# A change to a kernel

A Trainium2 kernel in raw Bass. Each change is traced through the code before it is run; then its result is given, and at the end why.

## The inputs

From the reference program:

~~~python
kernel_name = 'mk_vit_tower_cls_d1_tok_img256_r4_ca5121'
~~~

The reference program's inputs, by name, type and shape:

~~~text
x: float32 [128, 64, 64, 3]
cls_tok: float32 [1, 1, 64]
L0_tok_fc0_w: float32 [3, 32]
L0_tok_fc0_b: float32 [32]
L0_tok_sw0: float32 [32, 32, 20, 20]
L0_tok_cw0: float32 [32, 32]
L0_tok_cb0: float32 [32]
L0_tok_sw1: float32 [32, 32, 20, 20]
L0_tok_cw1: float32 [32, 32]
L0_tok_cb1: float32 [32]
L0_tok_sw2: float32 [32, 32, 20, 20]
L0_tok_cw2: float32 [32, 32]
L0_tok_cb2: float32 [32]
L0_tok_sw3: float32 [32, 32, 20, 20]
L0_tok_cw3: float32 [32, 32]
L0_tok_cb3: float32 [32]
L0_tok_fc1_w: float32 [32, 64]
L0_tok_fc1_b: float32 [64]
L0_tok_fc2_w: float32 [64, 1]
L0_tok_fc2_b: float32 [1]
L0_attn_in_w: float32 [64, 64]
L0_attn_in_b: float32 [64]
L0_attn_ln_g: float32 [64]
L0_attn_ln_b: float32 [64]
L0_attn_inproj_w: float32 [256, 64]
L0_attn_conv_w: float32 [128, 4]
L0_attn_conv_b: float32 [128]
L0_attn_xproj_w: float32 [48, 128]
L0_attn_dtproj_w: float32 [128, 16]
L0_attn_dtproj_b: float32 [128]
L0_attn_A_log: float32 [128, 16]
L0_attn_Dp: float32 [128]
L0_attn_outproj_w: float32 [64, 128]
L0_attn_out_w: float32 [64, 64]
L0_attn_out_b: float32 [64]
L0_attn_oln_g: float32 [64]
L0_attn_oln_b: float32 [64]
L0_ffn_gate_w: float32 [64, 16]
L0_ffn_gate_b: float32 [16]
L0_ffn_w1: float32 [16, 64, 128]
L0_ffn_b1: float32 [16, 128]
L0_ffn_w2: float32 [16, 128, 64]
L0_ffn_b2: float32 [16, 64]
L0_ffn_gamma: float32 [64]
L0_ffn_beta: float32 [64]
~~~

## The kernel

This version passes the check below. Parts that the changes do not touch are left out, as marked.

~~~python
import numpy as np
from contextlib import ExitStack
import concourse.bass as bass
from concourse import mybir
F32 = mybir.dt.float32
ACT = mybir.ActivationFunctionType
ALU = mybir.AluOpType
P = 128
B, H, W, CH, CIN = 128, 64, 64, 32, 3
M = 20
KR = 2 * M
CHUNK = 16
GI = 4
NG = CHUNK // GI
NCHUNK = B // CHUNK
LAYERS = 4
NB = 8
BC = 512
J = 4
KG = M // J
GX = NB * BC
DFT_N = 96
MIX_N = 2 * CHUNK
MIX_K = M // 2
FWD_C = [(0, 5), (5, 10), (10, 15), (15, 20), (20, 26), (26, CH)]
FC1 = 64
HALF = 64
# ... lines 28 to 60 left out
def fno_program(nc, t, nchunk=NCHUNK):
    ctx = ExitStack()
    with ctx:
        def sb(name, shape):
            return ctx.enter_context(nc.sbuf_tensor(name, shape, F32))
        def sem(name):
            return ctx.enter_context(nc.semaphore(name))
# ... lines 68 to 73 left out
        fc0_rhs = sb("fc0_rhs", [P, CH * 16])
# ... lines 75 to 79 left out
        fc1_bias = sb("fc1_bias", [P, 1])
        fc2_lhs = sb("fc2_lhs", [P, NB // 2, CH])
        fc2_bias = sb("fc2_bias", [P, 1])
        coords = sb("coords", [P, NB // 2 * P])
        mix_w = sb("mix_w", [P, KG * M, HALF])
        S = sb("S", [P, 2, KG, CHUNK, HALF])
        D = sb("D", [P, CH, 2 * HALF])
        V = sb("V", [P, P, CH])
        x_T = sb("x_T", [P, CH, P])
        x_X = sb("x_X", [P, NG, GX])
        Y = sb("Y", [P, 2 * KR, CH])
        y_flat = Y[:, :, :].rearrange("p k c -> p (k c)")
        rows_out = y_flat[:, 0:NG * BC].rearrange("p (g n) -> p g n", g=NG)
        N_G1 = 8
        g1 = x_T[:, :, :].rearrange("p c n -> p (c n)").rearrange("p (a n) -> p a n", a=N_G1)
        ev = [ctx.enter_context(nc.psum_tensor(f"ev{i}", [P, BC], F32)) for i in range(4)]
        ga = [ctx.enter_context(nc.psum_tensor(f"ga{i}", [P, BC], F32)) for i in range(4)]
        N_EV, N_GA = len(ev), len(ga)
        cleared = sem("cleared")
        const_in = sem("const_in")
        bias_ready = sem("bias_ready")
        coords_in = sem("coords_in")
        mixw_in = sem("mixw_in")
        ev_ready = sem("ev_ready")
        ev_taken = sem("ev_taken")
        ga_ready = sem("ga_ready")
        ga_taken = sem("ga_taken")
        g1_used = sem("g1_used")
        wait_passed = sem("fno_wait_passed")
        pool_passed = sem("pool_passed")
        x_written = sem("x_written")
        xt_ready = sem("xt_ready")
        rows_ready = sem("rows_ready")
        stored = sem("stored")
        TURN_D, INV_T, TURN_X, FWD_W, FWD_H, MIX_T = 5, 8, 8, len(FWD_C), 2, KG * M // MIX_K
        MIX_PAIRED = MIX_T // KG * (KG - 1)
        TURN_V = TURN_S = TURN_X // 2
        INV_V = INV_S = INV_T // 2
        EV_FIRST = NG * (TURN_V + FWD_W + FWD_H)
        EV_MID = MIX_T + NG * (TURN_D + INV_V + TURN_V + FWD_W + FWD_H)
        EV_LAST = MIX_T + NG * (TURN_D + INV_V + TURN_V + 1)
        EV_CHUNK = EV_FIRST + (LAYERS - 1) * EV_MID + EV_LAST
        GA_FIRST = NG * (NB + TURN_S)
        GA_MID = NG * (NB + TURN_S + INV_S)
        G1_T = 16
        GA_LAST = NG * (NB + TURN_S + INV_S + G1_T)
        GA_CHUNK = GA_FIRST + (LAYERS - 1) * GA_MID + GA_LAST
        XT_CHUNK = LAYERS * NG * NB
        def xt_done(kind, chunk, layer):
            return chunk * XT_CHUNK + (0 if kind == "first" else layer * (NG * NB) + NG * NB)
        def phases(eng, run):
            def chunk_phases(chunk):
                ev_c, ga_c = chunk * EV_CHUNK, chunk * GA_CHUNK
                run("first", chunk, ev_c, ga_c, None)
                with eng.Fori(0, LAYERS - 1) as layer:
                    run("mid", chunk, ev_c + layer * EV_MID + EV_FIRST, ga_c + layer * GA_MID + GA_FIRST, layer)
                run("last", chunk, ev_c + (EV_FIRST + (LAYERS - 1) * EV_MID), ga_c + (GA_FIRST + (LAYERS - 1) * GA_MID), LAYERS - 1)
            with eng.Fori(0, nchunk) as chunk:
                chunk_phases(chunk)
# ... lines 139 to 145 left out
        def _(pool):
            for tile in zeroed:
                pool.memset(tile, 0.0).then_inc(cleared, 1)
            pool.memset(coords[:, :], 1.0).then_inc(cleared, 1)
            def run(kind, chunk, ev0, ga0, layer):
                if kind == "last":
                    return
                done = xt_done(kind, chunk, layer)
                for g in range(NG):
                    for i in range(NB):
                        bc, h0 = i % 2, 16 * (i // 2)
                        pool.wait_ge(x_written, done + NB * g + i + 1)
                        pool.nop().then_inc(pool_passed, 1)
                        blocks = x_X[:, g, 2 * BC * (i // 2):2 * BC * (i // 2) + 2 * BC]
                        pool.tensor_copy(x_T[:, :, H * bc + h0:H * bc + h0 + 16].rearrange("p c (s n) -> p c s n", n=2),
                                         blocks.rearrange("p (s a n c) -> p a c s n", s=8, a=2, n=2)[:, bc])\
                            .then_inc(xt_ready, 1)
            phases(pool, run)
# ... lines 164 to 185 left out
        def _(sp):
            sp.wait_ge(cleared, len(zeroed) + 1)
            sp.nop().then_inc(stored, 16)
            def load_coords(chunk, g):
                rows = t["coords"][bass.ds(chunk * NG + g, 1), :, :].rearrange("a p n -> (a p) n")
                for bc in range(2):
                    sp.dma_start(coords[HALF * bc:HALF * bc + 48, :], rows[:, BC * bc:BC * bc + BC])\
                        .then_inc(coords_in, 16)
            def load_mix(l):
                for j in range(J):
                    j2 = j % 2
                    sp.dma_start(mix_w[CH * j:CH * j + CH, :, CH * j2:CH * j2 + CH], t["sw"][l * J + j])\
                        .then_inc(mixw_in, 16)
            load_coords(0, 0)
            with nc.allow_non_contiguous_dma(reason="small weights, once"):
                for dst, src in once:
                    sp.dma_start(dst, src).then_inc(const_in, 16)
            load_mix(0)
            def chunk_loads(chunk, more):
                for g in range(1, NG):
                    sp.wait_ge(ga_taken, chunk * GA_CHUNK + (g - 1) * (NB + TURN_S) + NB + 1)
                    load_coords(chunk, g)
                if more:
                    sp.wait_ge(ga_taken, chunk * GA_CHUNK + (NG - 1) * (NB + TURN_S) + NB + 1)
                    load_coords(chunk + 1, 0)
                for l in range(1, LAYERS):
                    sp.wait_ge(ev_taken, chunk * EV_CHUNK + EV_FIRST + (l - 1) * EV_MID + MIX_T + 1)
                    load_mix(l)
                if more:
                    sp.wait_ge(ev_taken, chunk * EV_CHUNK + EV_FIRST + (LAYERS - 1) * EV_MID + MIX_T + 1)
                    load_mix(0)
                for g in range(NG):
                    sp.wait_ge(rows_ready, chunk * NG + g + 2)
                    rows = t["maps"][bass.ds(chunk * NG + g, 1), :, :].rearrange("a p n -> (a p n)")
                    rows = rows.rearrange("(b a i q n w) -> a n i q b w", b=2, a=2, i=NB, q=4, n=2)
                    for q in range(J):
                        sp.dma_start(rows[q // 2, q % 2], rows_out[CH * q:CH * q + NB, g, :]
                                     .rearrange("i (q b w) -> i q b w", q=4, b=2)).then_inc(stored, 16)
            if nchunk > 1:
                with sp.Fori(0, nchunk - 1) as chunk:
                    chunk_loads(chunk, True)
            chunk_loads(nchunk - 1, False)
            sp.wait_ge(stored, 16 * J * nchunk * NG + 16)
        @block.tensor
        def _(pe):
            pe.nop().then_inc(g1_used, 1)
            pe.wait_ge(const_in, 16 * len(once))
            pe.wait_ge(bias_ready, 1)
            def run(kind, chunk, ev0, ga0, layer):
                n = {"ev": 0, "ga": 0}
                def ev_tile():
                    i = n["ev"]
                    pe.wait_ge(ev_taken, ev0 + max(i - N_EV + 1, 0) + 1)
                    n["ev"] += 1
                    return ev[i % N_EV]
                def ga_tile():
                    i = n["ga"]
                    pe.wait_ge(ga_taken, ga0 + max(i - N_GA + 1, 0) + 1)
                    n["ga"] += 1
                    return ga[i % N_GA]
                def ev_pair():
                    i = n["ev"]
                    pe.wait_ge(ev_taken, ev0 + max(i - N_EV + 2, 0) + 1)
                    n["ev"] += 2
                    passed()
                    return [ev[i % N_EV], ev[(i + 1) % N_EV]]
                def ga_pair():
                    i = n["ga"]
                    pe.wait_ge(ga_taken, ga0 + max(i - N_GA + 2, 0) + 1)
                    n["ga"] += 2
                    passed()
                    return [ga[i % N_GA], ga[(i + 1) % N_GA]]
                def passed():
                    pe.nop().then_inc(wait_passed, 1)
                def mix():
                    if kind == "last":
                        pe.wait_ge(mixw_in, (chunk * LAYERS + LAYERS) * (16 * J))
                    else:
                        pe.wait_ge(mixw_in, (chunk * LAYERS + layer + 1) * (16 * J))
                    for i in range(0, MIX_PAIRED, 2):
                        pair = ev_pair()
                        p, k0 = i // 4, i // 2 % 2 * MIX_K
                        for k in range(MIX_K):
                            for jj, ps in enumerate(pair):
                                row = slice(HALF * jj, HALF * jj + HALF)
                                for cc in range(2):
                                    kg = 2 * p + (jj ^ cc)
                                    last = pe.matmul(ps[HALF * cc:HALF * cc + HALF, MIX_N * k:MIX_N * k + MIX_N],
                                                     mix_w[row, kg * M + k0 + k, :],
                                                     S[row, 0, kg, :, 2 * (k0 + k):2 * (k0 + k) + 2],
                                                     start=True, stop=True)
                                if k == MIX_K - 1:
                                    last.then_inc(ev_ready, 1)
                            if i == 0 and k == 0:
                                pe.matmul(pair[0][:, 0:MIX_N], ident[0:CH, :], dc_bias[:, bass.ds(layer, 1), :]
                                          .rearrange("p a b -> p (a b)"), start=False, stop=True,
                                          skip_group_check=True)
                    for i in range(MIX_PAIRED, MIX_T):
                        ps = ev_tile()
                        passed()
                        k0 = (i - MIX_PAIRED) * MIX_K
                        for k in range(MIX_K):
                            for jj in range(2):
                                h = slice(HALF * jj, HALF * jj + HALF)
                                last = pe.matmul(ps[h, MIX_N * k:MIX_N * k + MIX_N], mix_w[h, (KG - 1) * M + k0 + k, :],
                                                 S[h, 0, KG - 1, :, 2 * (k0 + k):2 * (k0 + k) + 2], start=True, stop=True)
                        last.then_inc(ev_ready, 1)
                def turn_d(g):
                    for i in range(TURN_D):
                        ps = ev_tile()
                        for s in range(4):
                            u = 4 * i + s
                            bc, r, kg = u // (2 * KG), (u // KG) % 2, u % KG
                            b0 = g * GI + 2 * bc
                            rows = S[:, r, kg, b0:b0 + 2, :].rearrange("p b k -> p (b k)")
                            last = pe.transpose(ps[:, P * s:P * s + P], rows, ident)
                        last.then_inc(ev_ready, 1)
                    return n["ev"]
                def inverse_h(d_at):
                    pe.wait_ge(ev_taken, ev0 + d_at + 1)
                    for i in range(INV_T):
                        ps = ga_tile() if i % 2 else ev_tile()
                        for s in range(4):
                            last = pe.matmul(ps[0:HALF + KR, P * s:P * s + P], D[0:HALF + KR, 4 * i + s, 0:HALF + KR],
                                             inv_h[0:HALF + KR, :], start=True, stop=True)
                        last.then_inc(ga_ready if i % 2 else ev_ready, 1)
                    return n["ev"], n["ga"]
                def project_coords(g):
                    pe.wait_ge(coords_in, (chunk * NG + g + 1) * 32)
                    for i in range(NB // 2):
                        for bc, ps in enumerate(ga_pair()):
                            r = HALF * bc
                            pe.matmul(ps[:, :], coords[r:r + 49, P * i:P * i + P], fc0_rhs[r:r + 49, :],
                                      start=True, stop=True).then_inc(ga_ready, 1)
                def inverse_w_and_pointwise(g, v_at):
                    pe.wait_ge(ev_taken, ev0 + v_at[0] + 1)
                    pe.wait_ge(ga_taken, ga0 + v_at[1] + 1)
                    for i in range(NB // 2):
                        pair = ga_pair()
                        for bp in range(2):
                            for bc, ps in enumerate(pair):
                                r, n0 = HALF * bc, H * bp + 16 * i
                                pe.matmul(ps[HALF * bp:HALF * bp + HALF, :], inv_w[r:r + KR, :],
                                          V[r:r + KR, n0:n0 + 16, :].rearrange("p n c -> p (n c)"),
                                          start=True, stop=True)
                        for s in range(8):
                            for bc, ps in enumerate(pair):
                                r = HALF * bc
                                for bp in range(2):
                                    col = (8 * i + s) * P + HALF * bp
                                    last = pe.matmul(ps[HALF * bp:HALF * bp + HALF, HALF * s:HALF * s + HALF],
                                                     x_X[r:r + HALF, g, col:col + HALF], pw_rhs[r:r + HALF, :],
                                                     start=False, stop=True, skip_group_check=True)
                                if s == 7:
                                    last.then_inc(ga_ready, 1)
                def turn_x(g):
                    written = n["ga"] - NB
                    for i in range(TURN_X):
                        pe.wait_ge(ga_taken, ga0 + written + 2 * (i // 2) + 3)
                        passed()
                        ps = ga_tile() if i % 2 else ev_tile()
                        for q in range(4):
                            col = (4 * i + q) * P
                            last = pe.transpose(ps[:, P * q:P * q + P], x_X[:, g, col:col + P], ident)
                        last.then_inc(ga_ready if i % 2 else ev_ready, 1)
                    return n["ev"], n["ga"]
                def forward_w(g):
                    pe.wait_ge(xt_ready, xt_done(kind, chunk, layer) + NB * g + NB)
                    for c0, c1 in FWD_C:
                        ps = ev_tile()
                        passed()
                        for c in range(c0, c1):
                            col = 2 * KR * (c - c0)
                            for bc in range(2):
                                last = pe.matmul(ps[HALF * bc:HALF * bc + HALF, col:col + 2 * KR],
                                                 x_T[:, c, HALF * bc:HALF * bc + HALF], fwd_w[:, 0:2 * KR],
                                                 start=True, stop=True)
                        last.then_inc(ev_ready, 1)
                    return n["ev"]
                def forward_h(y_at):
                    pe.wait_ge(ev_taken, ev0 + y_at + 1)
                    for bp in range(2):
                        ps = ev_tile()
                        passed()
                        for kg in range(KG):
                            col = 2 * KR * kg
                            for r in range(2):
                                for jj in range(2):
                                    k0 = KR * bp + M * r + J * kg + 2 * jj
                                    last = pe.matmul(ps[HALF * jj:HALF * jj + HALF, col:col + 2 * KR],
                                                     Y[:, k0:k0 + 2, :].rearrange("p j c -> p (j c)"),
                                                     fwd_h[r][:, 0:2 * KR], start=r == 0, stop=r == 1)
                        last.then_inc(ev_ready, 1)
                def head(g, x_at, d_at):
                    gelu_at = []
                    v_at = None
                    def fc2(i):
                        pe.wait_ge(ga_taken, ga0 + gelu_at[i] + 1)
                        passed()
                        for q in range(J):
                            last = pe.matmul(fc2_ps[CH * q:CH * q + CH, :], fc2_lhs[:, i, :],
                                             g1[:, (J * i + q) % N_G1, :], start=i == 0, stop=i == NB // 2 - 1)
                        last.then_inc(g1_used if i < NB // 2 - 1 else ev_ready, 1)
                    for i in range(NB // 2):
                        pe.wait_ge(ev_taken, ev0 + x_at[0] - TURN_V + i + 2)
                        pe.wait_ge(ga_taken, ga0 + x_at[1] - TURN_S + i + 2)
                        passed()
                        for q in range(J):
                            ps = ga_tile()
                            passed()
                            r = CH * q
                            for half in range(2):
                                col = BC * (2 * i + half)
                                last = pe.matmul(ps[FC1 * half:FC1 * half + FC1, :], fc1_w[r:r + CH, :],
                                                 x_X[r:r + CH, g, col:col + BC], start=True, stop=True)
                            last.then_inc(ga_ready, 1)
                        gelu_at.append(n["ga"])
                        if i == 0:
                            if d_at is not None:
                                v_at = inverse_h(d_at)
                            fc2_ps = ev_tile()
                            passed()
                        else:
                            fc2(i - 1)
                    fc2(NB // 2 - 1)
                    return v_at
                v_at = None
                if kind != "first":
                    mix()
                    pe.wait_ge(ev_taken, ev0 + MIX_T + 1)
                    v_at = inverse_h(turn_d(0))
                for g in range(NG):
                    if kind == "first":
                        project_coords(g)
                    else:
                        inverse_w_and_pointwise(g, v_at)
                    x_at = turn_x(g)
                    more = kind != "first" and g + 1 < NG
                    if more:
                        d_at = turn_d(g + 1)
                    if kind == "last":
                        v_at = head(g, x_at, d_at if more else None)
                        continue
                    y_at = forward_w(g)
                    if more:
                        v_at = inverse_h(d_at)
# ... lines 432 to 434 left out
        def _(dve):
# ... lines 436 to 439 left out
            last.then_inc(bias_ready, 1)
            dve.nop().then_inc(ev_taken, 1)
            dve.nop().then_inc(rows_ready, 1)
            def run(kind, chunk, ev0, ga0, layer):
                n = {"ev": 0}
                def ev_tile():
                    i = n["ev"]
                    dve.wait_ge(ev_ready, ev0 + i + 1)
                    n["ev"] += 1
                    return ev[i % N_EV]
                def take(dst, src):
                    dve.tensor_copy(dst, src).then_inc(ev_taken, 1)
                def mix():
                    for i in range(MIX_T):
                        if i < MIX_PAIRED and i % 2 == 0:
                            dve.wait_ge(ev_ready, ev0 + i + 2)
                        ps = ev_tile()
                        if i == 0:
                            dve.tensor_copy(pw_rhs[:, :], pw_all[:, bass.ds(layer, 1), :].rearrange("p a n -> p (a n)"))
                        if i < MIX_PAIRED:
                            kg, k0 = 2 * (i // 4) + i % 2, i // 2 % 2 * MIX_K
                        else:
                            kg, k0 = KG - 1, (i - MIX_PAIRED) * MIX_K
                        z = ps[:, 0:MIX_K * MIX_N].rearrange("p (k b r) -> p b k r", k=MIX_K, r=2)
                        s = S[:, :, kg, :, 2 * k0:2 * (k0 + MIX_K)].rearrange("p s b (k r) -> p s b k r", r=2)
                        dve.tensor_scalar(s[:, 1, :, :, 1], z[:, :, :, 0], -1.0, None, ALU.mult)
                        dve.tensor_copy(s[:, 1, :, :, 0], z[:, :, :, 1])
                        take(s[:, 0], z)
                def turn_d():
                    for i in range(TURN_D):
                        bank = ev_tile()[:, :]
                        u = 4 * i
                        if u == 2 * KG - 2:
                            d = D[:, :, J * u:J * u + HALF].rearrange("p c (b k) -> p c b k", b=2)[:, :, :, 0:8]
                            take(d, bank.rearrange("p (b k c) -> p c b k", b=2, c=CH))
                        else:
                            k0 = HALF * (u // (2 * KG)) + J * (u % (2 * KG))
                            take(D[:, :, k0:k0 + 16], bank.rearrange("p (k c) -> p c k", c=CH))
                def inverse_h():
                    for i in range(0, INV_T, 2):
                        take(V[0:HALF + KR, :, 4 * i:4 * i + 4],
                             ev_tile()[0:HALF + KR, :].rearrange("p (c n) -> p n c", n=P))
                def turn_x(g):
                    for i in range(0, TURN_X, 2):
                        if kind != "last":
                            dve.wait_ge(xt_ready, xt_done(kind, chunk, layer) + NB * g + 2 * (i // 2) + 2)
                        take(x_X[:, g, BC * i:BC * i + BC], ev_tile()[:, :])
                def forward_w():
                    for c0, c1 in FWD_C:
                        take(Y[:, :, c0:c1],
                             ev_tile()[:, 0:2 * KR * (c1 - c0)].rearrange("p (c k) -> p k c", k=2 * KR))
                def forward_h(g):
                    for bp in range(2):
                        b0 = g * GI + bp
                        take(S[:, 0, :, b0:b0 + 3:2, 0:KR],
                             ev_tile()[:, 0:2 * KG * KR].rearrange("p (g b k) -> p g b k", b=2, g=KG))
                def maps(g):
                    dve.tensor_scalar(rows_out[:, g, :], ev_tile()[:, :], fc2_bias[:, :], None, ALU.add)\
                        .then_inc(ev_taken, 1)
                    dve.wait_ge(ev_taken, ev0 + n["ev"] + 1)
                    dve.nop().then_inc(rows_ready, 1)
                if kind != "first":
                    mix()
                    turn_d()
                    inverse_h()
                else:
                    dve.wait_ge(stored, chunk * (16 * J * NG) + 16)
                for g in range(NG):
                    turn_x(g)
# ... lines 509 to 511 left out
                    if kind != "last":
                        forward_w()
                    if more:
                        inverse_h()
                    if kind != "last":
                        forward_h(g)
                    if kind == "last":
# ... lines 519 to 521 left out
        def _(act):
            act.wait_ge(const_in, 16 * len(once))
            act.nop().then_inc(ga_taken, 1)
            def run(kind, chunk, ev0, ga0, layer):
                n = 0
                def inverse_h():
                    m = n
                    for i in range(1, INV_T, 2):
                        act.wait_ge(ga_ready, ga0 + m + 1)
                        act.activation(V[0:HALF + KR, :, 4 * i:4 * i + 4],
                                       ga[m % N_GA][0:HALF + KR, :].rearrange("p (c n) -> p n c", n=P), ACT.Copy)\
                            .then_inc(ga_taken, 1)
                        m += 1
                    return m
                if kind != "first":
                    n = inverse_h()
                for g in range(NG):
                    for i in range(NB):
                        act.wait_ge(ga_ready, ga0 + n - i + 2 * (i // 2) + 2)
                        f = ACT.Copy if kind == "first" else ACT.Gelu
                        bc, h0 = i % 2, 16 * (i // 2)
                        blocks = x_X[:, g, 2 * BC * (i // 2):2 * BC * (i // 2) + 2 * BC]
                        x_new = act.activation(blocks.rearrange("p (s a n) -> p s a n", s=8, a=2)[:, :, bc, :],
                                               ga[n % N_GA][:, :].rearrange("p (s n) -> p s n", s=8), f)
                        x_new.then_inc(ga_taken, 1)
                        if kind != "last":
                            act.wait_ge(ga_taken, ga0 + n + 2)
                            act.nop().then_inc(x_written, 1)
                        n += 1
                    for i in range(1, TURN_X, 2):
                        if kind != "last":
                            act.wait_ge(xt_ready, xt_done(kind, chunk, layer) + NB * g + 2 * (i // 2) + 2)
                        act.wait_ge(ga_ready, ga0 + n + 1)
                        act.activation(x_X[:, g, BC * i:BC * i + BC], ga[n % N_GA][:, :], ACT.Copy)\
                            .then_inc(ga_taken, 1)
                        n += 1
                    if kind == "mid" and g + 1 < NG:
                        n = inverse_h()
                    if kind == "last":
                        for m in range(G1_T):
                            if m == J and g + 1 < NG:
                                n = inverse_h()
                            act.wait_ge(ga_ready, ga0 + n + 1)
                            if m // J == 1:
                                act.wait_ge(rows_ready, chunk * NG + g + 1)
                            else:
                                act.wait_ge(g1_used, chunk * (NG * (J - 1)) + (J - 1) * g + max(m // J - 1, 0) + 1)
                            act.activation(g1[:, m % N_G1, :], ga[n % N_GA][:, :], ACT.Gelu, bias=fc1_bias[:, :])\
                                .then_inc(ga_taken, 1)
                            n += 1
            phases(act, run)
DM, DI, DS, DTR, DC, WS = 64, 128, 16, 16, 4, 32
SEQ = H + 1
BLK = 2048
HB = BLK // 2
NBLK = B * H // BLK
TAIL = B
NTOK = B * SEQ
NE, FF = 16, 128
EPS = 1e-5
BF16 = mybir.dt.bfloat16
U32 = mybir.dt.uint32
def token_program(nc, t):
    ctx = ExitStack()
    with ctx:
        def sb(name, shape, dt=F32):
            return ctx.enter_context(nc.sbuf_tensor(name, shape, dt))
        padded = []
        table = {}
        def sem(name, per_block=0):
            table[name] = (ctx.enter_context(nc.semaphore(name)), per_block)
            return name
        loads = []
        def load(name, shape, src):
            tile = sb(name, shape)
            loads.append((tile, src))
            return tile
        def twice(name, cols, src):
            tile = sb(name, [P, cols])
            for hf in range(2):
                loads.append((tile[DM * hf:DM * hf + DM, :], src))
            return tile
        def diagonal(name, rows, cols, src):
            tile = sb(name, [2 * rows, 2 * cols])
            padded.append(tile[:, :])
            for hf in range(2):
                loads.append((tile[rows * hf:rows * hf + rows, cols * hf:cols * hf + cols], src))
            return tile
        def column(name, n, src):
            return load(name, [n, 1], src.rearrange("(p a) -> p a", a=1))
        def columns(name, src):
            return twice(name, 1, src.rearrange("(p a) -> p a", a=1))
# ... lines 614 to 627 left out
        A = load("A", [DI, DS], t["A_log"])
# ... lines 629 to 644 left out
        NT = HB // P
# ... lines 646 to 669 left out
        psA = ctx.enter_context(nc.psum_tensor("psA", [P, BLK], F32))
        psB = ctx.enter_context(nc.psum_tensor("psB", [P, BLK], F32))
        N_ZERO = 4 + len(padded)
        NS_ALL = 2 * DS
        NC = HB // BC
        NM = NC * NE
# ... lines 676 to 728 left out
        CHAIN = 30
        block = ctx.enter_context(nc.Block())
        def blocks(eng, body):
            with eng.Fori(0, NBLK) as blk:
                body(blk, BLK, WS)
            body(NBLK, TAIL, 1)
        def stand_alone(eng):
            eng.nop().then_inc(S_(wait_passed), 1)
        def counters(eng, blk):
            seen, before = {}, {}
            def base(per):
                if per not in before:
                    before[per] = blk * per if isinstance(blk, int) else eng.snap(blk * per)
                return before[per]
            def wait(name, k=None, unit=1):
                s, per = table[name]
                k = seen.get(name, 0) + 1 if k is None else k
                seen[name] = k
                eng.wait_ge(s, base(per * unit) + k * unit)
            wait.base = base
            return wait
        def S_(name):
            return table[name][0]
        def cut(w):
            return [(c, min(BC, w - c)) for c in range(0, w, BC)]
        def both(tile, w, c=0, n=None, rows=slice(None)):
            return tile[rows, :].rearrange("p (h n) -> p h n", h=2)[:, :, c:c + (w // 2 if n is None else n)]
        def paired(ps, c, n):
            return ps[:, 2 * c:2 * c + 2 * BC].rearrange("p (h n) -> p h n", h=2)[:, :, 0:n]
        def scans(w):
            return 2 if w == BLK else 1
        def piece(tile, w, s, rows=slice(None)):
            return tile[rows, HB * s:HB * s + HB] if w == BLK else both(tile, w, rows=rows)
        def flat(tile, w, c0=0):
            if w == BLK:
                return tile[:, c0:c0 + HB]
            return tile[:, c0:c0 + w].rearrange("p (h n) -> p h n", h=2)
        @block.gpsimd
        def _(pool):
            pool.memset(eps[:, :], EPS).then_inc(S_(zeroed), 1)
            for d in decay:
                pool.memset(d[:, :], 0.0).then_inc(S_(zeroed), 1)
            for tile in padded:
                pool.memset(tile, 0.0).then_inc(S_(zeroed), 1)
            pool.memset(sel[:, :, :].rearrange("p a b -> p (a b)"), 0.0).then_inc(S_(zeroed), 1)
        @block.sync
        def _(sp):
            sp.wait_ge(S_(zeroed), N_ZERO)
            with nc.allow_non_contiguous_dma(reason="small weights, once"):
                for dst, src in loads:
                    sp.dma_start(dst[tuple(slice(None) for _ in dst.shape)], src).then_inc(S_(weights_in), 16)
                sp.dma_start(gate_b[:, :], t["gate_b"].rearrange("(a e) -> a e", a=1).to_broadcast([P, NE]))\
                    .then_inc(S_(weights_in), 16)
            sp.nop().then_inc(S_(stored), 16)
            gpb = B // GI // NBLK
            def load_raw(blk):
                src = t["maps"][bass.ds(blk * gpb, gpb), :, :].rearrange("g p n -> (g p n)")
                for hf in range(2):
                    sp.dma_start(raw[:, :, DM * hf:DM * hf + DM],
                                 src.rearrange("(h j n w) -> h n j w", h=2, n=P, w=W)[hf]).then_inc(S_(maps_in), 16)
            def store(blk):
                sp.wait_ge(S_(out_ready), blk + 2)
                for hf in range(2):
                    sp.dma_start(t["out"][:, bass.ds(blk * BLK + hf * HB, HB)], out_t[DM * hf:DM * hf + DM, :])\
                        .then_inc(S_(stored), 16)
            load_raw(0)
            with sp.Fori(0, NBLK - 1) as blk:
                sp.wait_ge(S_(raw_free), blk + 1)
                load_raw(blk + 1)
                store(blk)
            store(NBLK - 1)
            sp.wait_ge(S_(out_ready), NBLK + 2)
            tail = t["out"][:, B * H:NTOK].rearrange("d (k h i) -> h d k i", k=NBLK, h=2)
            for hf in range(2):
                sp.dma_start(tail[hf], out_t[DM * hf:DM * hf + DM, 0:TAIL // 2].rearrange("p (k i) -> p k i", k=NBLK))\
                    .then_inc(S_(stored), 16)
            sp.wait_ge(S_(stored), 16 * (2 * (NBLK + 1) + 1))
# ... lines 806 to 816 left out
                def packed(ps, lhs, rhs, stop=True):
                    for c, n in cut(hw):
                        last = pe.matmul(ps[:, c:c + n], lhs[:, :], rhs[:, c:c + n], start=True, stop=stop)
                    return last
# ... lines 821 to 880 left out
                    def chunks(tile, rows=slice(None)):
                        if w == BLK:
                            return [(c, n, tile[rows, HB * s + c:HB * s + c + n]) for c, n in cut(HB)]
                        return [(0, w, both(tile, w, rows=rows))]
# ... lines 885 to 966 left out
        def _(act):
            act.wait_ge(S_(weights_in), 16 * (len(loads) + 1))
            act.wait_ge(S_(zeroed), N_ZERO)
            act.activation(A[:, :], A[:, :], ACT.Exp).then_inc(S_(a_ready), 1)
            act.wait_ge(S_(consts_ready), 1)
            def body(blk, w, win):
                wait = counters(act, blk)
                hw = w // 2
                nt, tp = max(hw // P, 1), min(hw, P)
                def layernorm():
                    wait(centered)
                    act.activation(sq[:, 0:hw], psA[:, 0:hw], ACT.Square).then_inc(S_(squared), 1)
                    wait(variance)
                    act.activation(std[0:tp, 0:2 * nt], psB[0:tp, 0:2 * nt], ACT.Sqrt, bias=eps[0:tp, :])\
                        .then_inc(S_(std_ready), 1)
                    act.activation(cen[:, 0:hw], psA[:, 0:hw], ACT.Copy).then_inc(S_(cen_ready), 1)
                layernorm()
                layernorm()
                wait(z_ready)
                act.activation(both(sz, w), both(psB, w), ACT.Silu).then_inc(S_(sz_ready), 1)
                for c, n in cut(hw):
                    wait(conv_ready)
                    act.activation(both(u, w, c, n), both(conv, w, c, n), ACT.Silu, bias=conv_b[:, :])\
                        .then_inc(S_(u_ready), 1)
                for c, n in cut(hw):
                    wait(draw_ready)
                    act.activation(both(delta, w, c, n), paired(psA, c, n), ACT.Abs, bias=dt_b[:, :])\
                        .then_inc(S_(abs_ready), 1)
                wait(abs_ready, len(cut(hw)))
                act.activation(both(delta, w), both(delta, w), ACT.Exp, scale=-1.0).then_inc(S_(exp_ready), 1)
                wait(exp_ready)
                act.activation(both(delta, w), both(delta, w), ACT.Ln, bias=1.0).then_inc(S_(ln_ready), 1)
                wait(delta_ready)
                if win > 1:
                    for i in range(NS_ALL):
                        s, n = i // DS, i % DS
                        if i >= 2:
                            wait(scanned, i - 1)
                        d = decay[i % 2][:, :].rearrange("p (a b) -> p a b", b=WS)[:, :, 1:WS]
                        src = piece(delta, w, s).rearrange("p (a b) -> p a b", b=WS)[:, :, 1:WS]
                        act.activation(d, src, ACT.Exp, scale=A[:, n:n + 1]).then_inc(S_(decay_ready), 1)
                layernorm()
                layernorm()
                wait(top_ready)
                act.activation(gw[0:tp, 0, 0:2 * nt], gw[0:tp, 0, 0:2 * nt], ACT.Exp).then_inc(S_(ge_ready), 1)
                i = 0
                for c, n in cut(hw):
                    for e in range(NE):
                        wait(hid_ready, i + 1)
                        if i >= 2:
                            wait(gated, i - 1)
                        act.activation(hid[i % 2][:, :, 0:n],
                                       psA[:, HB:2 * HB].rearrange("p (h n) -> p h n", h=2)[:, :, 0:n], ACT.Relu,
                                       bias=b1[:, e:e + 1]).then_inc(S_(relu_ready), 1)
                        i += 1
                layernorm()
            blocks(act, body)
# ... lines 1024 to 1042 left out
                def link(ins):
                    n_link[0] += 1
                    ins.then_inc(S_(chain), 1)
                    dve.wait_ge(S_(chain), wait.base(CHAIN) + n_link[0])
# ... lines 1047 to 1188 left out
def lay_out(x):
# ... lines 1190 to 1194 left out
    out = {
# ... lines 1196 to 1202 left out
        "iota": np.tile(np.arange(NE, dtype=np.float32), (P, 1)),
# ... lines 1204 to 1215 left out
def declare(nc, arrays):
    return {k: nc.dram_tensor(f"in_{k}", v.shape, mybir.dt.from_np(v.dtype), kind="ExternalInput").ap()
            for k, v in arrays.items()}
def kernel(**inputs):
# ... lines 1220 to 1224 left out
    t["maps"] = nc.dram_tensor("maps", (B // GI, P, P), F32).ap()
    t["out"] = nc.dram_tensor("out", (DM, NTOK), F32, kind="ExternalOutput").ap()
# ... lines 1227 to 1235 left out
~~~

## The check

Each version is built for the chip and then run in the instruction-level simulator with its race detector on. The run must end, and the outputs must be finite and agree with the reference within bounds. A version can fail by a data race, a semaphore race, a deadlock, NaN or inf, wrong values, a read of memory that it has not written, or a refusal by the build. The simulator fills memory that was never written with NaN and refuses most reads of bytes that still belong to an earlier tile.

## Change 1, to the kernel above

~~~diff
--- before.py
+++ after.py
@@ -80,7 +80,7 @@
         fc1_bias = sb("fc1_bias", [P, 1])
         fc2_lhs = sb("fc2_lhs", [P, NB // 2, CH])
         fc2_bias = sb("fc2_bias", [P, 1])
-        coords = sb("coords", [P, NB // 2 * P])
+        coords = sb("coords", [P, 2, NB // 2 * P])
         mix_w = sb("mix_w", [P, KG * M, HALF])
         S = sb("S", [P, 2, KG, CHUNK, HALF])
         D = sb("D", [P, CH, 2 * HALF])
@@ -116,13 +116,13 @@
         TURN_V = TURN_S = TURN_X // 2
         INV_V = INV_S = INV_T // 2
         EV_FIRST = NG * (TURN_V + FWD_W + FWD_H)
-        EV_MID = MIX_T + NG * (TURN_D + INV_V + TURN_V + FWD_W + FWD_H)
-        EV_LAST = MIX_T + NG * (TURN_D + INV_V + TURN_V + 1)
+        EV_MID = MIX_T + NG * TURN_D + NG * (INV_V + TURN_V + FWD_W + FWD_H)
+        EV_LAST = MIX_T + NG * TURN_D + INV_V + (NG - 1) * INV_T + NG * (TURN_V + 1)
         EV_CHUNK = EV_FIRST + (LAYERS - 1) * EV_MID + EV_LAST
         GA_FIRST = NG * (NB + TURN_S)
         GA_MID = NG * (NB + TURN_S + INV_S)
         G1_T = 16
-        GA_LAST = NG * (NB + TURN_S + INV_S + G1_T)
+        GA_LAST = INV_S + NG * (NB + TURN_S + G1_T)
         GA_CHUNK = GA_FIRST + (LAYERS - 1) * GA_MID + GA_LAST
         XT_CHUNK = LAYERS * NG * NB
         def xt_done(kind, chunk, layer):
@@ -146,12 +146,15 @@
         def _(pool):
             for tile in zeroed:
                 pool.memset(tile, 0.0).then_inc(cleared, 1)
-            pool.memset(coords[:, :], 1.0).then_inc(cleared, 1)
+            pool.memset(coords[:, :, :].rearrange("p a n -> p (a n)"), 1.0).then_inc(cleared, 1)
             def run(kind, chunk, ev0, ga0, layer):
                 if kind == "last":
                     return
                 done = xt_done(kind, chunk, layer)
                 for g in range(NG):
+                    if kind == "first" and g:
+                        pool.wait_ge(ev_ready, ev0 + (g - 1) * (TURN_V + FWD_W + FWD_H) + TURN_V + FWD_W)
+                        pool.nop().then_inc(pool_passed, 1)
                     for i in range(NB):
                         bc, h0 = i % 2, 16 * (i // 2)
                         pool.wait_ge(x_written, done + NB * g + i + 1)
@@ -189,7 +192,7 @@
             def load_coords(chunk, g):
                 rows = t["coords"][bass.ds(chunk * NG + g, 1), :, :].rearrange("a p n -> (a p) n")
                 for bc in range(2):
-                    sp.dma_start(coords[HALF * bc:HALF * bc + 48, :], rows[:, BC * bc:BC * bc + BC])\
+                    sp.dma_start(coords[HALF * bc:HALF * bc + 48, g % 2, :], rows[:, BC * bc:BC * bc + BC])\
                         .then_inc(coords_in, 16)
             def load_mix(l):
                 for j in range(J):
@@ -197,17 +200,19 @@
                     sp.dma_start(mix_w[CH * j:CH * j + CH, :, CH * j2:CH * j2 + CH], t["sw"][l * J + j])\
                         .then_inc(mixw_in, 16)
             load_coords(0, 0)
+            load_coords(0, 1)
             with nc.allow_non_contiguous_dma(reason="small weights, once"):
                 for dst, src in once:
                     sp.dma_start(dst, src).then_inc(const_in, 16)
             load_mix(0)
             def chunk_loads(chunk, more):
-                for g in range(1, NG):
-                    sp.wait_ge(ga_taken, chunk * GA_CHUNK + (g - 1) * (NB + TURN_S) + NB + 1)
+                for g in range(2, NG):
+                    sp.wait_ge(ga_taken, chunk * GA_CHUNK + (g - 2) * (NB + TURN_S) + NB + 1)
                     load_coords(chunk, g)
                 if more:
-                    sp.wait_ge(ga_taken, chunk * GA_CHUNK + (NG - 1) * (NB + TURN_S) + NB + 1)
-                    load_coords(chunk + 1, 0)
+                    for g in range(2):
+                        sp.wait_ge(ga_taken, chunk * GA_CHUNK + (NG - 2 + g) * (NB + TURN_S) + NB + 1)
+                        load_coords(chunk + 1, g)
                 for l in range(1, LAYERS):
                     sp.wait_ge(ev_taken, chunk * EV_CHUNK + EV_FIRST + (l - 1) * EV_MID + MIX_T + 1)
                     load_mix(l)
@@ -301,23 +306,23 @@
                             last = pe.transpose(ps[:, P * s:P * s + P], rows, ident)
                         last.then_inc(ev_ready, 1)
                     return n["ev"]
-                def inverse_h(d_at):
+                def inverse_h(d_at, shared=True):
                     pe.wait_ge(ev_taken, ev0 + d_at + 1)
                     for i in range(INV_T):
-                        ps = ga_tile() if i % 2 else ev_tile()
+                        ps = ga_tile() if shared and i % 2 else ev_tile()
                         for s in range(4):
                             last = pe.matmul(ps[0:HALF + KR, P * s:P * s + P], D[0:HALF + KR, 4 * i + s, 0:HALF + KR],
                                              inv_h[0:HALF + KR, :], start=True, stop=True)
-                        last.then_inc(ga_ready if i % 2 else ev_ready, 1)
+                        last.then_inc(ga_ready if shared and i % 2 else ev_ready, 1)
                     return n["ev"], n["ga"]
                 def project_coords(g):
                     pe.wait_ge(coords_in, (chunk * NG + g + 1) * 32)
                     for i in range(NB // 2):
                         for bc, ps in enumerate(ga_pair()):
                             r = HALF * bc
-                            pe.matmul(ps[:, :], coords[r:r + 49, P * i:P * i + P], fc0_rhs[r:r + 49, :],
+                            pe.matmul(ps[:, :], coords[r:r + 49, g % 2, P * i:P * i + P], fc0_rhs[r:r + 49, :],
                                       start=True, stop=True).then_inc(ga_ready, 1)
-                def inverse_w_and_pointwise(g, v_at):
+                def inverse_w_and_pointwise(g, v_at, behind=None):
                     pe.wait_ge(ev_taken, ev0 + v_at[0] + 1)
                     pe.wait_ge(ga_taken, ga0 + v_at[1] + 1)
                     for i in range(NB // 2):
@@ -338,9 +343,11 @@
                                                      start=False, stop=True, skip_group_check=True)
                                 if s == 7:
                                     last.then_inc(ga_ready, 1)
-                def turn_x(g):
-                    written = n["ga"] - NB
-                    for i in range(TURN_X):
+                        if i == 0 and behind is not None:
+                            behind()
+                def turn_x(g, part=range(TURN_X), written=None):
+                    written = n["ga"] - NB if written is None else written
+                    for i in part:
                         pe.wait_ge(ga_taken, ga0 + written + 2 * (i // 2) + 3)
                         passed()
                         ps = ga_tile() if i % 2 else ev_tile()
@@ -376,19 +383,13 @@
                                                      Y[:, k0:k0 + 2, :].rearrange("p j c -> p (j c)"),
                                                      fwd_h[r][:, 0:2 * KR], start=r == 0, stop=r == 1)
                         last.then_inc(ev_ready, 1)
-                def head(g, x_at, d_at):
-                    gelu_at = []
-                    v_at = None
-                    def fc2(i):
-                        pe.wait_ge(ga_taken, ga0 + gelu_at[i] + 1)
-                        passed()
-                        for q in range(J):
-                            last = pe.matmul(fc2_ps[CH * q:CH * q + CH, :], fc2_lhs[:, i, :],
-                                             g1[:, (J * i + q) % N_G1, :], start=i == 0, stop=i == NB // 2 - 1)
-                        last.then_inc(g1_used if i < NB // 2 - 1 else ev_ready, 1)
-                    for i in range(NB // 2):
-                        pe.wait_ge(ev_taken, ev0 + x_at[0] - TURN_V + i + 2)
-                        pe.wait_ge(ga_taken, ga0 + x_at[1] - TURN_S + i + 2)
+                def last_group(g, v_at, behind):
+                    inverse_w_and_pointwise(g, v_at, behind)
+                    written = n["ga"] - NB
+                    gelu_at, x_at = [], []
+                    def fc1(i):
+                        pe.wait_ge(ev_taken, ev0 + x_at[i // 2][0] - TURN_V // 2 + i % 2 + 2)
+                        pe.wait_ge(ga_taken, ga0 + x_at[i // 2][1] - TURN_S // 2 + i % 2 + 2)
                         passed()
                         for q in range(J):
                             ps = ga_tile()
@@ -400,32 +401,53 @@
                                                  x_X[r:r + CH, g, col:col + BC], start=True, stop=True)
                             last.then_inc(ga_ready, 1)
                         gelu_at.append(n["ga"])
-                        if i == 0:
-                            if d_at is not None:
-                                v_at = inverse_h(d_at)
-                            fc2_ps = ev_tile()
-                            passed()
-                        else:
-                            fc2(i - 1)
-                    fc2(NB // 2 - 1)
-                    return v_at
+                    def fc2(i):
+                        pe.wait_ge(ga_taken, ga0 + gelu_at[i] + 1)
+                        passed()
+                        for q in range(J):
+                            last = pe.matmul(fc2_ps[CH * q:CH * q + CH, :], fc2_lhs[:, i, :],
+                                             g1[:, (J * i + q) % N_G1, :], start=i == 0, stop=i == NB // 2 - 1)
+                        last.then_inc(g1_used if i < NB // 2 - 1 else ev_ready, 1)
+                    x_at.append(turn_x(g, range(TURN_X // 2), written))
+                    fc1(0)
+                    x_at.append(turn_x(g, range(TURN_X // 2, TURN_X), written))
+                    v_next = None
+                    if g + 1 < NG:
+                        d_at = turn_d(g + 1)
+                        fc1(1)
+                        v_next = inverse_h(d_at, shared=False)
+                    else:
+                        fc1(1)
+                    fc2_ps = ev_tile()
+                    passed()
+                    fc2(0)
+                    fc1(2)
+                    fc2(1)
+                    fc1(3)
+                    fc2(2)
+                    return v_next, lambda: fc2(3)
                 v_at = None
                 if kind != "first":
                     mix()
                     pe.wait_ge(ev_taken, ev0 + MIX_T + 1)
                     v_at = inverse_h(turn_d(0))
+                if kind == "first":
+                    project_coords(0)
+                if kind == "last":
+                    behind = None
+                    for g in range(NG):
+                        v_at, behind = last_group(g, v_at, behind)
+                    behind()
+                    return
                 for g in range(NG):
-                    if kind == "first":
-                        project_coords(g)
-                    else:
+                    if kind != "first":
                         inverse_w_and_pointwise(g, v_at)
                     x_at = turn_x(g)
                     more = kind != "first" and g + 1 < NG
                     if more:
                         d_at = turn_d(g + 1)
-                    if kind == "last":
-                        v_at = head(g, x_at, d_at if more else None)
-                        continue
+                    if kind == "first" and g + 1 < NG:
+                        project_coords(g + 1)
                     y_at = forward_w(g)
                     if more:
                         v_at = inverse_h(d_at)
@@ -475,8 +497,8 @@
                         else:
                             k0 = HALF * (u // (2 * KG)) + J * (u % (2 * KG))
                             take(D[:, :, k0:k0 + 16], bank.rearrange("p (k c) -> p c k", c=CH))
-                def inverse_h():
-                    for i in range(0, INV_T, 2):
+                def inverse_h(step=2):
+                    for i in range(0, INV_T, step):
                         take(V[0:HALF + KR, :, 4 * i:4 * i + 4],
                              ev_tile()[0:HALF + KR, :].rearrange("p (c n) -> p n c", n=P))
                 def turn_x(g):
@@ -512,7 +534,7 @@
                     if kind != "last":
                         forward_w()
                     if more:
-                        inverse_h()
+                        inverse_h(1 if kind == "last" else 2)
                     if kind != "last":
                         forward_h(g)
                     if kind == "last":
@@ -548,27 +570,32 @@
                             act.wait_ge(ga_taken, ga0 + n + 2)
                             act.nop().then_inc(x_written, 1)
                         n += 1
-                    for i in range(1, TURN_X, 2):
+                    def turn_x(i):
                         if kind != "last":
                             act.wait_ge(xt_ready, xt_done(kind, chunk, layer) + NB * g + 2 * (i // 2) + 2)
                         act.wait_ge(ga_ready, ga0 + n + 1)
                         act.activation(x_X[:, g, BC * i:BC * i + BC], ga[n % N_GA][:, :], ACT.Copy)\
                             .then_inc(ga_taken, 1)
-                        n += 1
+                        return n + 1
+                    def fc1(i):
+                        for m in range(J * i, J * i + J):
+                            act.wait_ge(ga_ready, ga0 + n + m - J * i + 1)
+                            if i == 1:
+                                act.wait_ge(rows_ready, chunk * NG + g + 1)
+                            else:
+                                act.wait_ge(g1_used, chunk * (NG * (J - 1)) + (J - 1) * g + max(i - 1, 0) + 1)
+                            act.activation(g1[:, m % N_G1, :], ga[(n + m - J * i) % N_GA][:, :], ACT.Gelu,
+                                           bias=fc1_bias[:, :]).then_inc(ga_taken, 1)
+                        return n + J
+                    for i in range(1, TURN_X, 2):
+                        n = turn_x(i)
+                        if kind == "last" and i == TURN_X // 2 - 1:
+                            n = fc1(0)
+                    if kind == "last":
+                        for i in range(1, J):
+                            n = fc1(i)
                     if kind == "mid" and g + 1 < NG:
                         n = inverse_h()
-                    if kind == "last":
-                        for m in range(G1_T):
-                            if m == J and g + 1 < NG:
-                                n = inverse_h()
-                            act.wait_ge(ga_ready, ga0 + n + 1)
-                            if m // J == 1:
-                                act.wait_ge(rows_ready, chunk * NG + g + 1)
-                            else:
-                                act.wait_ge(g1_used, chunk * (NG * (J - 1)) + (J - 1) * g + max(m // J - 1, 0) + 1)
-                            act.activation(g1[:, m % N_G1, :], ga[n % N_GA][:, :], ACT.Gelu, bias=fc1_bias[:, :])\
-                                .then_inc(ga_taken, 1)
-                            n += 1
             phases(act, run)
 DM, DI, DS, DTR, DC, WS = 64, 128, 16, 16, 4, 32
 SEQ = H + 1
~~~

### Trace

1. Hunks, in order.
 - `coords` gains a slot axis, `[P, 2, 512]`.
 - `EV_MID` is regrouped. `EV_LAST` and `GA_LAST` get new totals.
 - Pool: the memset covers both coords slots, and a wait on `ev_ready` plus a `pool_passed` nop is added for groups 1 to 3 of "first".
 - `load_coords` writes slot `g % 2`.
 - SP: `load_coords(0, 1)` is issued at the start, and later loads run two groups ahead. Semaphores are `coords_in` and `ga_taken`.
 - PE `inverse_h` gains `shared`, `project_coords` reads slot `g % 2`, and `inverse_w_and_pointwise` gains `behind`.
 - PE `turn_x` can run in parts. `head` becomes `last_group`, with `fc1`, `fc2` and a deferred `fc2(3)`.
 - PE main loop: `project_coords(g + 1)` moves before `forward_w(g)`.
 - DVE `inverse_h(step)`.
 - ACT: `turn_x(i)` and `fc1(i)` are interleaved, and its `inverse_h` in the group loop of "last" is removed.

2. Counts. MIX_T = 10, TURN_D = 5, INV_T = 8, TURN_V = 4, NG = 4. PE in "last" takes ev tiles: mix 10, turn_d(0) 5, shared inverse 4, then turn_x 4*4, turn_d 3*5, unshared inverse 3*8, fc2 4. That totals 78. `EV_LAST` = 10+20+4+24+20 = 78. For ga it is 4 + 4*(8+4+16) = 116, which equals `GA_LAST`. `EV_MID` = 10+20+64 = 94, the old value. Bank indices restart in each phase, and the first tile waits `ev0 + 1`, so all earlier tiles are drained.

3. Does the order of ga tiles agree between PE and ACT in "last"? PE in group 0: 8 pointwise (4..11), turn_x parts 1 and 3 (12, 13), fc1(0) (14..17), turn_x parts 5 and 7 (18, 19), fc1(1..3) (20..31). ACT does 8 Gelu, `turn_x(1)`, `turn_x(3)`, `fc1(0)` at `i == 3`, `turn_x(5)`, `turn_x(7)`, then `fc1(1..3)`. The sequences are equal, including the last group.

4. The ev order on DVE: turn_x 4, turn_d 5, inverse 8 by `inverse_h(1 ...)`, maps 1. PE issues 2+2, 5, 8 and then fc2_ps. The DVE call of turn_d in the loop lies in lines left out and is not judged. V gets all eight column blocks, since `4 * i` runs over 0..28. PE waits `ev0 + v_at[0] + 1` before reading V, so V is complete.

5. Are the fc1 operands ready? fc1(0) needs turn tiles 0 and 1. With an ev count of 19+2 = 21 in group 0, it waits `ev0 + 21 - 2 + 0 + 2` = ev0+21, so tile 19 is taken (base 1). fc1(1) waits ev0+22, tile 20. fc1(2) uses `x_at[1]` with count 23 and waits ev0+23, tile 21. The ga form matches. `written` is passed to both halves of turn_x, so its pair waits keep their base.

6. Reuse of g1. fc1(0) writes slots 0..3 after `g1_used` 3g+1, which is fc2(2) of g-1. fc1(1) writes slots 4..7 after `rows_ready` chunk*4+g+1. That is maps(g-1), which follows the deferred fc2(3). fc1(2) and fc1(3) wait for fc2(0) and fc2(1). No slot is overwritten early.

7. Can this order hang? For ACT at fc1(1) of group 1, rows_ready needs fc2(3) of group 0. PE issues that after pair 0 of group 1, and it waits only for `gelu_at[3]` of group 0, which ACT handled before its group 1 Gelus. DVE's maps(0) precedes its turn_x(1). fc2(0) precedes fc1(2), and fc2(1) precedes fc1(3), as ACT needs. For the last group, `behind()` runs before `return`. No cycle is found.

8. x_T in "first". project_coords(1) now precedes forward_w(0), so pool could overwrite x_T early. The new wait for g=1 is `ev0 + 0 + 4 + 6` = ev0+10. `ev_ready` has no starting nop, and forward_w(0) holds tiles 4..9, so the tenth increment is its last. For g=3 it is ev0+34, where tiles 28..33 are forward_w(2). Both are exact. Could it block? ACT takes project(1) tiles without pool, and forward_w(0) drains through DVE, so it progresses. turn_x(1) has `written` = 20-8 = 12, the start of project(1).

9. coords bytes. Partition row 48 or 112 stays 1.0 in both slots, as DMA fills only 48 rows. Overwriting slot 0 with group 2 waits ga_taken 0+8+1, project(0) drained. Chunk+1 group 0 waits 24+8+1, which is project(2), the last reader of slot 0. Group 1 waits 36+8+1, project(3). The write-after-read side holds. The growth is 2048 bytes per partition.

10. Is the read-after-write side ordered? PE waits `coords_in` at `(chunk * NG + g + 1) * 32`. Each load_coords makes two DMAs of 16 each. Before the change, group 1 was loaded only after `ga_taken` showed project(0) tiles drained, which followed PE passing 32, so one group was in flight at a time. Now SP issues `load_coords(0, 0)` and `load_coords(0, 1)` back to back, with nothing between: four DMAs and 64 increments pending on one semaphore. PE's first wait is for 32.

11. Which increments can meet 32? The Trainium skill's DMA page says completion is not FIFO per issuing engine, since each engine's part posts its own +1. It warns of exactly two DMAs in flight on one semaphore, where a later one's early increments fill the count. So 16 from slot 0's bc=0 and 16 from either slot 1 DMA also make 32, while slot 0's bc=1 rows are still landing. PE would then read `coords[64:113, 0, ...]` unordered with its write.

12. Does another wait close this? PE first waits `const_in` at 16*len(once) and `bias_ready`. Those DMAs follow on the same SP queue but use another semaphore, and by the DMA page completion is not FIFO per issuing engine. Nothing on SP waits on coords_in. The gap also recurs in steady state: group 2 is issued when project(0) tiles drain, which proves nothing about group 1, so PE's wait for 64 can be met by group 2's increments.

13. The other DMA semaphores differ. `mixw_in` is waited at whole sets, and the next set waits for ev_taken past the mix. `const_in` is waited at its total. `stored` is waited at all stores issued so far. Only `coords_in` now has a partial wait over several outstanding groups.

14. Weighing. Tile counts, banks, g1, x_T, V and the end of "last" close as far as the printed lines show. The `coords_in` wait for 32 does not: it can be met by different increments, at the first PE projection on any schedule. The matching data race on coords is its consequence, while the ambiguous wait itself comes first. Values could well be right if the DMAs happened to finish in order. The forecast is a semaphore race on `coords_in`.

Verdict before the run: it fails with a semaphore race (chance of passing: 14 in 100).

### Result

The version failed with a semaphore race.

~~~text
SemaphoreRace: PE (I-1097) waits for semaphore $103 coords_in >= 96, which can be met by SP (I-522) (incremented it to 80), SP (I-527) (incremented it to 96) and also by SP (I-537) (incremented it to 112), SP (I-542) (incremented it to 128): on hardware the wait may pass after either.
~~~

## Trying a fix

Steps 10 to 12 found it. The message catches it at group 2 rather than at 32: PE waits `coords_in` >= 96, meant for I-522 and I-527, but group 3's I-537 and I-542 share the counter. Each coords slot needs its own semaphore.

~~~diff
--- before.py
+++ after.py
@@ -99,5 +99,5 @@
         const_in = sem("const_in")
         bias_ready = sem("bias_ready")
-        coords_in = sem("coords_in")
+        coords_in = [sem(f"coords_in{a}") for a in range(2)]
         mixw_in = sem("mixw_in")
         ev_ready = sem("ev_ready")
@@ -194,5 +194,5 @@
                 for bc in range(2):
                     sp.dma_start(coords[HALF * bc:HALF * bc + 48, g % 2, :], rows[:, BC * bc:BC * bc + BC])\
-                        .then_inc(coords_in, 16)
+                        .then_inc(coords_in[g % 2], 16)
             def load_mix(l):
                 for j in range(J):
@@ -317,5 +317,5 @@
                     return n["ev"], n["ga"]
                 def project_coords(g):
-                    pe.wait_ge(coords_in, (chunk * NG + g + 1) * 32)
+                    pe.wait_ge(coords_in[g % 2], (chunk * (NG // 2) + g // 2 + 1) * 32)
                     for i in range(NB // 2):
                         for bc, ps in enumerate(ga_pair()):
~~~

Each slot gains 32 per load, twice a chunk, so group 2 waits for 64 on slot 0. The next load into a slot follows `ga_taken` for the projection that read it, so its increments come after that wait. Two groups still load ahead. One semaphore more is needed, and a left-out line naming `coords_in` would break the build. A hidden race in the reordered last phase remains possible, though its printed counts close. Chance of passing: 85 in 100.

The patched version passed the check.

The pass confirms that one semaphore per slot removes the reported race, and that neither the spare semaphore nor a left-out line broke the build. It cures the fault without added order: SP still loads two groups ahead, and each wait now counts all the loads issued so far into its own slot. No other printed place needs the same mend. It shows nothing of a chip, where the patched version was not run.

## Why change 1 failed

A wait for at least a count is safe against an increment that it did not count when that increment is ordered after the wait, or after the increments that it counted. Group 3's had neither order. Before the change, each load waited on `ga_taken` for a tile of the previous group's projection, so its increments came after PE's wait for that group.

The rule about DMAs is on the Trainium skill's DMA page, which also reports stale rows on trn2 from a semaphore shared by two DMAs in flight. A chip could be harmed too (not run).

The trace in hindsight. The forecast was right. Steps 10 to 12 decided it, and step 12's steady-state remark is the mechanism that the message shows, one group later.

Step 14 goes too far in "at the first PE projection on any schedule". The reported wait is that of the third projection. Nor does the message bear out step 11's claim about the wait for 32, or step 12's about 64 and that the `const_in` wait closes nothing. Why those two waits were not reported is not shown; PE's earlier `const_in` wait is a likely reason.

The counts 78, 94 and 116, and the new Pool waits of 10 and 34, recount correctly. The patched version keeps the same schedule and passes, so the deadlock, `g1` and `x_T` doubts are settled for the simulator. Step 4 leaves DVE's loop call of `turn_d` to lines left out.

To carry over. When a change lets DMA loads run one buffer slot further ahead, check that every increment which a wait on their semaphore does not count is ordered after that wait, or after the increments that it counts. Where one is ordered after neither, one semaphore per slot in flight is a cure that keeps the loads ahead, provided that the next load into a slot still follows the wait for the last one.
